# A change to a kernel

A Trainium2 kernel in raw Bass for eight cores. Each change is traced through the code before it is run; then its result is given, and at the end why.

## The inputs

From the reference program:

~~~python
kernel_name = 'mk_audio_tower_d1_tok_audfeat512_r4_d1e34b'
~~~

The reference program's inputs, by name, type and shape, before any split over the cores:

~~~text
x: float32 [32, 256, 23]
L0_tok_W: float32 [128, 115]
L0_tok_b: float32 [128]
L0_tok_gamma: float32 [128]
L0_tok_beta: float32 [128]
L0_attn_W_dq: float32 [128, 64]
L0_attn_W_uq: float32 [64, 128]
L0_attn_W_qr: float32 [64, 16]
L0_attn_W_dkv: float32 [128, 85]
L0_attn_W_ukv: float32 [85, 256]
L0_attn_W_kr: float32 [128, 16]
L0_attn_W_o: float32 [128, 128]
L0_attn_q_ln_g: float32 [64]
L0_attn_q_ln_b: float32 [64]
L0_attn_kv_ln_g: float32 [85]
L0_attn_kv_ln_b: float32 [85]
L0_ffn_gw1: float32 [128, 64]
L0_ffn_gb1: float32 [64]
L0_ffn_gw2: float32 [64, 8]
L0_ffn_gb2: float32 [8]
L0_ffn_we1: float32 [8, 128, 256]
L0_ffn_be1: float32 [8, 256]
L0_ffn_we2: float32 [8, 256, 128]
L0_ffn_be2: float32 [8, 128]
~~~

## The kernel

This version passes the check below. Parts that the changes do not touch are left out, as marked.

~~~python
from contextlib import ExitStack
import numpy as np
import concourse.bass as bass
from concourse import mybir
F32 = mybir.dt.float32
F32R = mybir.dt.float32r
BF16 = mybir.dt.bfloat16
ALU = mybir.AluOpType
ACT = mybir.ActivationFunctionType
AX = mybir.AxisListType
CORES = 8
B_ALL, T_IN, D_IN = 32, 256, 23
B = B_ALL // CORES
CTX = 5
T = T_IN - (CTX - 1)
# ... lines 16 to 18 left out
D = 128
N_TOK = B * T
CH = 2 * T
N_CH = N_TOK // CH
CONV_CH = B_ALL * T // CH
CT = CH // TILE
HEADS, DH, R = 8, 16, 2
DQ = DH + R
Q_PROJ, KV_PROJ = D // 2, 2 * D // 3
ROT = HEADS * R
EXPERTS, HID = 8, 256
# ... lines 30 to 33 left out
PROJ_W = 3 * D + 4 * ROT
STAT_W = D + Q_PROJ + KV_PROJ + 1
FRAME_PARTS = (1, 1, 2, 3, 3, 3, 3)
RING = 3
# ... lines 38 to 44 stand in the diff
PREPARED = 10
# ... lines 46 to 54 stand in the diff
    views, at = {}, 0
    for name, rows, cols in pack:
        views[name] = tile[0:rows, at:at + cols]
        at += cols
    return views
def wait(eng, sem, value):
    if value > 0:
        eng.wait_ge(sem, value)
def build(nc, A, out):
    ctx = ExitStack()
    with ctx:
        def sb(name, shape, dt=F32, where=ctx):
            return where.enter_context(nc.sbuf_tensor(name, shape, dt))
        def sem(name):
            return ctx.enter_context(nc.semaphore(name))
        h = sb("h", [D, N_TOK])
        pack = sb("pack", [128, width(PACK)])
        ffn_pack = sb("ffn_pack", [128, width(FFN_PACK)])
        token_pack = sb("token_pack", [TILE, width(TOKEN_PACK)])
        conv_in = sb("conv_in", [128, D + 3])
# ... lines 75 to 81 stand in the diff
        w1_hi = sb("w1_hi", [D, EXPERTS * HID], F32R)
        w1_lo = sb("w1_lo", [D, EXPERTS * HID], F32R)
        w2_hi = sb("w2_hi", [D, EXPERTS * HID], F32R)
        w2_lo = sb("w2_lo", [D, EXPERTS * HID], F32R)
# ... lines 86 to 109 left out
        rt = [sb(f"rt{i}", [TILE, CT, EXPERTS]) for i in range(6)]
        rs = sb("rs", [TILE, 6, CT])
        cat = sb("cat", [TILE, CT, 2 * EXPERTS], F32R)
        comb_t = [sb(f"comb_t{c}", [2 * EXPERTS, CH], F32R) for c in range(N_CH)]
# ... lines 114 to 121 stand in the diff
        stack = [sb(f"stack{i}", [128, 2, 4, T], F32R) for i in range(2)]
        neg_max = [sb(f"neg_max{i}", [TILE, 2, 2, 4]) for i in range(2)]
        neg_max_t = [sb(f"neg_max_t{i}", [HEADS, T], F32R) for i in range(2)]
        sq2 = sb("sq2", [TILE, CT, D])
# ... lines 126 to 132 stand in the diff
            yk_t = sb("yk_t", [KV_PROJ, D], where=raw_mem)
            wq_g = sb("wq_g", [Q_PROJ, D + 2 * ROT], where=raw_mem)
            wk_g = sb("wk_g", [KV_PROJ, 2 * D], where=raw_mem)
        act_f = [sb(f"act_f{i}", [D, 2, CH]) for i in range(2)]
        act_hi = [sb(f"act_hi{i}", [D, 2, CH], F32R) for i in range(2)]
        act_lo = [sb(f"act_lo{i}", [D, 2, CH], F32R) for i in range(2)]
        with ExitStack() as conv_mem:
            def cb(name, shape, dt=F32):
                return sb(name, shape, dt, conv_mem)
            frames = cb("frames", [K_PAD, B_ALL * T])
            relu_own = cb("relu_own", [D, N_TOK])
            relu_other = [cb(f"relu_other{i}", [D, CH]) for i in range(RING)]
# ... lines 145 to 155 left out
        o_feat = sb("o_feat", [D, T])
        with ExitStack() as square_mem:
            squares = sb("squares", [TILE, 2 * B, STAT_W], where=square_mem)
        stack.append(sb("stack2", [128, 2, 4, T], F32R))
# ... lines 160 to 166 stand in the diff
        eye_bf, mask = masks[:, 0, :], masks[:, 1:5, :]
        ps = ctx.enter_context(nc.psum_tensor("ps", [128, 8, 512], F32))
        def bank(k, rows, cols, at=0):
            return ps[0:rows, k, at:at + cols]
        def spread_bank(n):
            return BC if n < EXPERTS else BC + n % 2
        TR = 0
# ... lines 174 to 194 stand in the diff
            return relu_own[:, c * CH:c * CH + CH] if c < N_CH else relu_other[c % RING][:, :]
        def group_tiles(g):
            return slice(2 * GROUPS[g][0], 2 * GROUPS[g][1])
        def group(x, g):
            return x[:, GROUPS[g][0] * T:GROUPS[g][1] * T]
        def chunk(x, c):
            return x[:, c * CH:c * CH + CH]
        block = ctx.enter_context(nc.Block())
        @block.sync
        def _(sp):
            at = 0
            for n, s_part_in in zip(FRAME_PARTS, s_frames):
                cols = slice(at * CH, (at + n) * CH)
                sp.dma_start(frames[:, cols], A["frames"][:, cols]).then_inc(s_part_in, 16)
                at += n
            sp.dma_start(pick_raw[:, :, :], A["pick"]).then_inc(s_pick, 16)
            sp.dma_start(token_pack[:, :], A["token_pack"]).then_inc(s_token, 16)
            sp.dma_start(masks[:, :, :], A["masks"]).then_inc(s_masks, 16)
            sp.dma_start(w1_raw[:, :], A["we1"]).then_inc(s_raw1, 16)
            sp.dma_start(w2_raw[:, :], A["we2"]).then_inc(s_raw2, 16)
            sp.dma_start(ffn_pack[:, :], A["ffn_pack"]).then_inc(s_ffn_in, 16)
            for b in range(B):
                p = b % 2
                sp.wait_ge(s_mt_out, b + 1)
                for half in range(2):
                    row = SLOT * half + STACK
                    sp.dma_start(stack[b % 3][row:row + 1, 0, :, :].bitcast(F32),
                                 neg_max_t[p][4 * half:4 * half + 4, :].bitcast(F32)).then_inc(s_m_dma[p], 16)
            for c in range(N_CH):
# ... lines 224 to 230 stand in the diff
        @block.gpsimd
        def _(pool):
            pool.memset(held[:, :], 0.0)
            pool.memset(cell[:, 0:1], 0.0).then_inc(s_cell, 1)
            pool.memset(cell[:, 1:2], 1.0).then_inc(s_cell, 1)
# ... lines 236 to 240 left out
            pool.wait_ge(s_cell, 2)
            pool.wait_ge(s_pool_c, 3)
            for b in range(2):
                for side in range(2):
                    fill = cell[:, side:side + 1].rearrange("p (a b c) -> p a b c", a=1, b=1)
                    pool.tensor_copy(slots[b][:, :, side, :, STACK:],
                                     fill.to_broadcast([TILE, 2, HEADS, SLOT - STACK])).then_inc(s_pool_c, 1)
# ... lines 248 to 269 left out
            def split_weights(k):
# ... lines 271 to 275 left out
                cols = slice(k % W_PIECES * n, k % W_PIECES * n + n)
                pool.tensor_copy(hi[:, cols], raw[:, cols]).then_inc(s_wsplit, 1)
                pool.wait_ge(s_wsplit, 2 * k + 1)
                pool.tensor_tensor(lo[:, cols], raw[:, cols], hi[:, cols].bitcast(F32), ALU.subtract)\
                    .then_inc(s_wsplit, 1)
            def rotate(b):
# ... lines 282 to 284 left out
                pool.tensor_tensor(ra, ra, trig, ALU.mult).then_inc(s_pool, 1)
                pool.wait_ge(s_pool, b + 1)
                rr = rope[q][:, :, :, :, :].rearrange("p t s a (h r) -> p (t s) a h r", r=R)
                pool.tensor_tensor(x_tok[q][:, :, :, :, DH:].rearrange("p t s h r -> p (t s) h r"),
                                   rr[:, :, 0], rr[:, :, 1], ALU.add).then_inc(s_rope, 1)
            def causal(b, parts):
                p = b % 2
                for k in parts:
                    units, t = ((2, p1[p][:, :, :, :]), (4, p0[p][:, 0:2, :, 0:TILE]), (6, p0[p][:, 2:4, :, 0:TILE]))[k]
                    wait(pool, s_masked, 3 * b + k)
# ... lines 295 to 317 left out
            rotate(1)
            for k in range(8, 11):
                split_weights(k)
            pool.wait_ge(s_ffn_in, 16)
# ... lines 322 to 327 stand in the diff
                if i >= 2:
                    causal(i - 2, (2,))
                split_weights(9 + 2 * i)
                if i + 1 < B:
                    split_weights(10 + 2 * i)
                causal(i - 1, (0, 1))
# ... lines 334 to 357 stand in the diff
            act.dma_start(conv_in[:, :], A["conv_in"]).then_inc(s_conv_in, 16)
            act.dma_start(pack[:, :], A["pack"]).then_inc(s_pack, 16)
            act.wait_ge(s_cell, 2)
            act.activation(warm[:, 0:1], cell[:, 1:2], ACT.Sqrt)
            act.wait_ge(s_conv_in, 16)
            for c in range(CONV_CH):
# ... lines 364 to 366 left out
                act.activation(relu_out(c), bank(c % 4, D, CH), ACT.Relu, bias=conv_bias).then_inc(s_relu, 1)
# ... lines 368 to 375 left out
            act.activation(stat_hi[:, :], bank(4, D, STAT_W), ACT.Identity).then_inc(s_fold_hi, 1)
            act.wait_ge(s_fold, 3)
            act.activation(proj_hi[:, :], bank(5, D, PROJ_W), ACT.Identity).then_inc(s_fold_hi, 1)
# ... lines 379 to 381 left out
            for g in range(len(GROUPS)):
                act.activation(group(hs_hi, g), group(relu_own, g), ACT.Identity, scale=vecs[:, 8:9],
                               bias=vecs[:, 9:10]).then_inc(s_hs_hi, 1)
# ... lines 385 to 392 left out
            def slots_high(b):
# ... lines 394 to 396 left out
                wait(act, s_tr, 4 * (b - 1))
                if b == 0:
                    act.wait_ge(s_pool_c, 3 + 4 + B)
# ... lines 400 to 416 left out
            def exp(b, u):
                half, k = u % 2, u // 2
# ... lines 419 to 424 left out
            def values_out(b):
                act.wait_ge(s_pv, b + 1)
                wait(act, s_ot, b)
                act.activation(o_sb[:, :, :], bank(M0, D, 2 * T).rearrange("p (a b) -> p a b", a=2), ACT.Identity)\
                    .then_inc(s_o_out, 1)
            def feat_out(b):
                act.wait_ge(s_nt, b + 1)
                wait(act, s_wo, b)
                act.activation(o_feat[:, :], bank(M1, D, T), ACT.Identity).then_inc(s_nt_out, 1)
            def gate_square(c):
                act.wait_ge(s_cen, c + 1)
                act.activation(sq2[:, :, :], bank(G[c], TILE, 4 * D).rearrange("p (a b) -> p a b", a=4), ACT.Square,
                               scale=float(D ** -0.5)).then_inc(s_sq2, 1)
            def gate_high(c):
                act.wait_ge(s_xt, c + 1)
                act.activation(chunk(xh, c), bank(G[c], D, CH), ACT.Identity).then_inc(s_xh, 1)
            def gate_relu(c):
                act.wait_ge(s_gate, c + 1)
                wait(act, s_logit, c)
                act.activation(gh[0:64, :], bank(G[c], 64, CH), ACT.Relu, bias=gb1).then_inc(s_gh, 1)
            def router_exp(c):
                act.wait_ge(s_router, R_END * c + R_EXP)
                act.activation(rt[0][:, :, :], rt[1][:, :, :], ACT.Exp).then_inc(s_rexp, 1)
            def router_tanh(c):
                act.wait_ge(s_router, R_END * c + R_DIFF)
                act.activation(rs[:, 4, :], rs[:, 3, :], ACT.Tanh, scale=0.5).then_inc(s_rexp, 1)
            def combine_out(c):
                act.wait_ge(s_ct, c + 1)
                act.activation(comb_t[c][:, :], bank(G[c], 2 * EXPERTS, CH), ACT.Identity).then_inc(s_ct_out, 1)
# ... lines 454 to 506 left out
            def gelu(n):
                e, p = n % EXPERTS, n % 3
                wait(act, s_low0, n - 2)
                wait(act, s_low1, n - 2)
                for half in range(2):
# ... lines 512 to 545 stand in the diff
            count = {}
            def link(ins, s=s_prep):
                count[s] = count.get(s, 0) + 1
                ins.then_inc(s, 1)
# ... lines 550 to 556 left out
            V.tensor_reduce(vecs[:, 11:12], wdq, AX.X, ALU.add).then_inc(s_rowsum, 1)
            V.tensor_reduce(vecs[:, 13:14], wdkv[:, 0:KV_PROJ], AX.X, ALU.add).then_inc(s_rowsum, 1)
            for c in range(CONV_CH):
                dve.wait_ge(s_relu, c + 1)
                V.bn_stats(bn[:, c, :], relu_out(c)).then_inc(s_bn, 1)
                if c == FOLD + 1:
                    dve.wait_ge(s_fold, 1)
                    V.tensor_copy(yq_t[:, :], bank(6, Q_PROJ, D)).then_inc(s_fold_lo, 1)
                    V.tensor_copy(yk_t[:, :], bank(6, KV_PROJ, D, D)).then_inc(s_fold_lo, 1)
# ... lines 566 to 571 left out
            V.tensor_scalar(v, var, EPS, None, ALU.add).then_inc(s_bn, 1)
            V.tensor_scalar(neg, mean, -1.0, None, ALU.mult).then_inc(s_prep, 1)
# ... lines 574 to 579 left out
            V.tensor_tensor(gr, r, gamma, ALU.mult).then_inc(s_prep, 1)
# ... lines 581 to 584 left out
            V.scalar_tensor_tensor(vecs[:, 9:10], vecs[:, 8:9], neg, beta, op0=ALU.mult, op1=ALU.add).then_inc(s_bn, 1)
# ... lines 586 to 646 left out
            def neg_maximum(b, u):
                half, k = u % 2, u // 2
# ... lines 649 to 653 left out
                V.tensor_reduce(dst, src, AX.X, ALU.max, negate=True).then_inc(s_max, 1)
            def normalise(b):
                dve.wait_ge(s_ot, b + 1)
                wait(dve, s_nt, b)
                o = bank(M1, TILE, 512).rearrange("p (a c) -> p a c", c=32)
                V.reciprocal(o_rec[:, :, :], o[:, :, DH:DH + 1]).then_inc(s_rec, 1)
                dve.wait_ge(s_rec, b + 1)
                V.tensor_tensor(o_tok[:, :, :].rearrange("p t (a d) -> p (t a) d", d=DH), o[:, :, 0:DH],
                                o_rec[:, :, :].to_broadcast([TILE, 16, DH]), ALU.mult).then_inc(s_o_norm, 1)
            def residual(b):
                dve.wait_ge(s_wo, b + 1)
                hb = h[:, b * T:(b + 1) * T]
                V.scalar_tensor_tensor(hb, bank(M0, D, T), o_bias[:, :], hb, op0=ALU.add, op1=ALU.add)\
                    .then_inc(s_resid, 1)
            def gate_var(c):
                dve.wait_ge(s_sq2, c + 1)
                V.tensor_reduce(st2[:, 0, :], sq2[:, :, :], AX.X, ALU.add).then_inc(s_chain2, 1)
                dve.wait_ge(s_chain2, 4 * c + 1)
                V.tensor_scalar(st2[:, 3, :], st2[:, 0, :], EPS, None, ALU.add).then_inc(s_var2, 1)
            def gate_rstd(c):
                r, w, v = (st2[:, k, :] for k in (1, 2, 3))
                dve.wait_ge(s_pow, c + 1)
                V.tensor_tensor(w, r, r, ALU.mult).then_inc(s_chain2, 1)
                dve.wait_ge(s_chain2, 4 * c + 2)
                V.scalar_tensor_tensor(w, w, -0.5, v, op0=ALU.mult, op1=ALU.mult).then_inc(s_chain2, 1)
                dve.wait_ge(s_chain2, 4 * c + 3)
                V.scalar_tensor_tensor(r, w, 1.5, r, op0=ALU.add, op1=ALU.mult).then_inc(s_chain2, 1)
            def gate_norm(c):
                dve.wait_ge(s_chain2, 4 * c + 4)
                wait(dve, s_xt, c)
                V.tensor_tensor(xn[:, :, :], bank(G[c], TILE, 4 * D).rearrange("p (a b) -> p a b", a=4),
                                st2[:, 1, :].rearrange("p (a b) -> p a b", b=1).to_broadcast([TILE, CT, D]),
                                ALU.mult).then_inc(s_xn, 1)
# ... lines 687 to 690 left out
            def router(c, ops):
                shape = [TILE, CT, EXPERTS]
                logits = bank(G[c], TILE, CT * EXPERTS).rearrange("p (t e) -> p t e", e=EXPERTS)
                t = [x[:, :, :] for x in rt]
                r = [rs[:, k, :] for k in range(6)]
                ranks = rank.rearrange("p (a e) -> p a e", a=1).to_broadcast(shape)
# ... lines 697 to 704 stand in the diff
                        return V.tensor_tensor(sel, sel, ranks, ALU.mult)
                    if k == 3:
                        return V.tensor_reduce(tmp, sel, AX.X, ALU.max)
                    return V.tensor_tensor(sel, sel, over(tmp), ALU.is_equal)
                for k in ops:
                    if k == 0:
                        dve.wait_ge(s_logit, c + 1)
                        op = V.tensor_reduce(r[0], logits, AX.X, ALU.max)
                    else:
                        dve.wait_ge(s_router, R_END * c + k)
                    if k == 1:
# ... lines 716 to 735 stand in the diff
                        op = V.tensor_scalar(r[2], r[4], 0.5, 0.5, ALU.mult, ALU.add)
                    elif k == 19:
                        op = V.tensor_tensor(t[0], t[3], over(r[1]), ALU.mult)
                    elif k == 20:
                        op = V.tensor_tensor(t[1], t[5], over(r[2]), ALU.mult)
                    elif k == 21:
                        op = V.tensor_tensor(t[2], t[0], t[1], ALU.add)
                    elif k == 22:
                        wait(dve, s_ct, c)
# ... lines 745 to 793 left out
            residual(B - 3)
            gate_var(0)
            gate_rstd(0)
            gate_norm(0)
            gate_low(0)
# ... lines 799 to 867 stand in the diff
            def three(dst, w_hi, w_lo, x_hi, x_lo, first=True, last=True):
                mm(dst, w_hi, x_hi, start=first, stop=False)
                mm(dst, w_hi, x_lo, start=False, stop=False)
                return mm(dst, w_lo, x_hi, start=False, stop=last)
            def fold():
# ... lines 873 to 886 left out
                mm(bank(7, D, 1, 300), wk_raw[:, D:], kv_gb[:, 1:2], start=True, stop=True).then_inc(s_fold, 1)
# ... lines 888 to 894 left out
            for c in range(CONV_CH):
                if c in first_of:
                    pe.wait_ge(first_of[c], 16)
                wait(pe, s_relu, c - 3)
                mm(bank(c % 4, D, CH), conv_w, chunk(frames, c), start=True, stop=True).then_inc(s_conv, 1)
                if c == FOLD:
                    pe.wait_ge(s_prepared, PREPARED)
                    mm(bank(6, Q_PROJ, D), wdq, centre, start=True, stop=True)
                    mm(bank(6, KV_PROJ, D, D), wdkv[:, 0:KV_PROJ], centre, start=True, stop=True).then_inc(s_fold, 1)
            fold()
            keep_warm(WARM[5], M0)
            def stat(g):
# ... lines 907 to 909 left out
                for j in range(tiles.start, tiles.stop):
                    t = slice(j * TILE, (j + 1) * TILE)
                    last = three(bank(j, TILE, STAT_W), hs_hi[:, t], hs_lo[:, t], stat_hi[:, :], stat_lo[:, :])
                last.then_inc(s_stat, 1)
            def project(b):
# ... lines 915 to 920 left out
                for t in range(2):
                    tt = slice(b * T + t * TILE, b * T + (t + 1) * TILE)
                    last = three(bank(Y[b] + t, TILE, PROJ_W), hs_hi[:, tt], hs_lo[:, tt], proj_hi[:, :], proj_lo[:, :])
                last.then_inc(s_proj, 1)
            def to_stack(b, k):
# ... lines 926 to 931 left out
                for t in range(2):
                    wait(pe, (s_tr_act, s_tr_dve)[t], 2 * b + k)
                    for j in range(4):
                        src = slots[b % 2][:, t, 1 - k, 2 * j:2 * j + 2, :].rearrange("p h d -> p (h d)")
                        last = mm(bank(TR + t, D, TILE, j * TILE), src, eye_r[:, :], start=True, stop=True)
                    last.then_inc(s_tr, 1)
            def score(b, u):
                half, k, st = u % 2, u // 2, stack[b % 3]
# ... lines 940 to 961 left out
            def score_t(b, u):
                half, k, st = u % 2, u // 2, stack[b % 3]
# ... lines 964 to 970 left out
                if k == 0:
                    dst = bank(P + half, TILE, 4 * TILE).rearrange("p (a b) -> p a b", a=4)
                    for j in range(4):
                        last = mm(dst[:, j], st[rows, 1, j, TILE:], st[rows, 0, j, TILE:], start=True, stop=True)
                else:
                    dst = bank(P + half, TILE, 2 * T).rearrange("p (a b) -> p a b", a=2)
                    for j in range(2):
                        m = 2 * k - 2 + j
                        last = mm(dst[:, j], st[rows, 1, m, 0:TILE], st[rows, 0, m, :], start=True, stop=True)
                last.then_inc(s_st, 1)
            def max_t(b):
                pe.wait_ge(s_max, 6 * b + 6)
                for t in range(2):
                    last = nc.tensor.transpose(bank(S, HEADS, TILE, t * TILE),
# ... lines 985 to 987 left out
            def values(b):
# ... lines 989 to 996 left out
                for g in range(2):
# ... lines 998 to 1000 left out
                    for j in range(4):
                        last = mm(o[32 * j:32 * j + 32, g, TILE:], v_ones[b][:, 1, 4 * g + j, :],
                                  p1[q][:, j, g, :], start=False, stop=True, skip_group_check=True)
                last.then_inc(s_pv, 1)
            def values_t(b):
# ... lines 1006 to 1008 left out
                for t in range(2):
                    for g in range(2):
                        last = nc.tensor.transpose(bank(M1, TILE, D, (2 * t + g) * D),
                                                   o_sb[:, g, t * TILE:t * TILE + TILE], eye)
                last.then_inc(s_ot, 1)
            def normed_t(b):
                pe.wait_ge(s_o_norm, b + 1)
                for t in range(2):
                    last = nc.tensor.transpose(bank(M1, D, TILE, t * TILE), o_tok[:, t, :], eye[0:TILE, 0:TILE])
                last.then_inc(s_nt, 1)
            def output(b):
                pe.wait_ge(s_nt_out, b + 1)
                mm(bank(M0, D, T), wo_t, o_feat[:, :], start=True, stop=True).then_inc(s_wo, 1)
            def gate_centre(c):
                pe.wait_ge(s_resid, 2 * c + 2)
                if c == 0:
                    pe.wait_ge(s_tr_act, 2 * B)
                    pe.wait_ge(s_tr_dve, 2 * B)
                for j in range(CT):
                    t = slice(c * CH + j * TILE, c * CH + (j + 1) * TILE)
                    last = mm(bank(G[c], TILE, D, j * D), h[:, t], centre, start=True, stop=True)
                last.then_inc(s_cen, 1)
            def gate_t(c):
                pe.wait_ge(s_xn, c + 1)
                for j in range(CT):
                    last = nc.tensor.transpose(bank(G[c], D, TILE, j * TILE), xn[:, j, :], eye[0:TILE, 0:TILE])
                last.then_inc(s_xt, 1)
            def gate(c):
                pe.wait_ge(s_xl, c + 1)
                if c == 0:
                    pe.wait_ge(s_gsplit, 2)
                three(bank(G[c], 64, CH), gw1_hi[:, :], gw1_lo[:, :], chunk(xh, c), chunk(xl, c)).then_inc(s_gate, 1)
            def logits(c):
                pe.wait_ge(s_gh, c + 1)
                for j in range(CT):
                    last = mm(bank(G[c], TILE, EXPERTS, EXPERTS * j), gh[:, j * TILE:j * TILE + TILE], gw2,
                              start=True, stop=True)
                last.then_inc(s_logit, 1)
            def combine_t(c):
                pe.wait_ge(s_router, R_END * (c + 1))
                for j in range(CT):
                    last = mm(bank(G[c], 2 * EXPERTS, TILE, j * TILE), cat[:, j, :], eye_r[:, :], start=True, stop=True)
                last.then_inc(s_ct, 1)
            def up(n):
                c, e = divmod(n, EXPERTS)
                if n < 2:
                    pe.wait_ge(*((s_mt_out, B), (s_exp, 6 * B))[n])
                    pe.wait_ge(s_wsplit, 4 * W_PIECES)
                for half in range(2):
                    wait(pe, s_gelu, 2 * (n - 2) + half + 1)
                    cols = slice(e * HID + half * D, e * HID + half * D + D)
                    three(bank(UP + 2 * (n % 2) + half, D, CH), w1_hi[:, cols], w1_lo[:, cols],
                          chunk(xh, c), chunk(xl, c)).then_inc(s_up, 1)
            def spread(n):
                c, e = divmod(n, EXPERTS)
# ... lines 1064 to 1081 stand in the diff
            project(0)
            keep_warm(WARM[0], M1)
            stat(1)
            pe.wait_ge(s_v, 1)
# ... lines 1086 to 1092 left out
            for i in range(B - 1):
# ... lines 1094 to 1130 left out
                if i == 0:
                    pe.wait_ge(s_fold_lo, 7)
                    mm(bank(M0, D, 1, 300), wo_t, v_bias[:, :], start=True, stop=True).then_inc(s_fold, 1)
# ... lines 1134 to 1153 left out
            pe.wait_ge(s_mt_out, B)
# ... lines 1155 to 1165 left out
            up(0)
            output(z - 1)
            up(1)
            values(z)
# ... lines 1170 to 1198 stand in the diff
    return np.concatenate([np.pad(arrays[n], ((0, rows - arrays[n].shape[0]), (0, cols - arrays[n].shape[1])))
                           for n, _, cols in pack], 1)
def kernel(**inputs):
# ... lines 1202 to 1210 left out
    one_of = np.eye(EXPERTS, dtype=np.float32)
    common = {
        "conv_in": np.concatenate([np.pad(a["L0_tok_W"].T, ((0, D - K_IN), (0, 0))),
                                   np.stack([a["L0_tok_b"], a["L0_tok_gamma"], a["L0_tok_beta"]], 1)], 1),
        "pack": packed(PACK, {
            "wdq": t["W_dq"], "wdkv": t["W_dkv"], "wkr": t["W_kr"],
            "wo_t": t["W_o"].T.reshape(4, 2, DH, D).transpose(1, 0, 2, 3).reshape(D, D),
            "eye": np.eye(128, dtype=np.float32), "centre": (np.eye(D) - 1.0 / D).astype(np.float32),
            "wq_raw": np.concatenate([t["W_uq"], t["W_qr"]], 1),
            "wk_raw": np.concatenate([t["W_ukv"][:, :D], t["W_ukv"][:, D:].reshape(KV_PROJ, 4, 2, DH)
# ... lines 1221 to 1233 stand in the diff
    common = {f"in_{n}_dram": np.ascontiguousarray(v) for n, v in common.items()}
    frames = np.concatenate([a["x"][:, i:i + T].transpose(2, 0, 1) for i in range(CTX)]
                            + [np.zeros((K_PAD - K_IN, B_ALL, T), np.float32)], 0)
    per_core = []
    for core in range(CORES):
# ... lines 1239 to 1247 left out
~~~

## The check

Each version is built for the chip and then run in the instruction-level simulator with its race detector on. The run must end, and the outputs must be finite and agree with the reference within bounds. A version can fail by a data race, a semaphore race, a deadlock, NaN or inf, wrong values, a read of memory that it has not written, or a refusal by the build. The simulator fills memory that was never written with NaN and refuses most reads of bytes that still belong to an earlier tile.

## Change 1, to the kernel above

~~~diff
--- before.py
+++ after.py
@@ -38,7 +38,7 @@
 FOLD = 10
 W_PIECES = 8
 UNITS = N_CH * EXPERTS
-LAG = 3
+LAG = 4
 GROUPS = ((0, 1), (1, B))
 WARM = (8, 5, 8, 3, 8, 11, 6, 8, 8, 4)
 BUSY = {"slots": 1, "stack": 0, "maxima": 2, "masked": 0, "values": 1, "row": 3}
@@ -46,9 +46,9 @@
 PACK = (("wdq", D, Q_PROJ), ("wdkv", D, KV_PROJ + 1), ("wkr", D, 2 * ROT), ("wo_t", D, D), ("eye", 128, 128),
         ("centre", D, D), ("wq_raw", Q_PROJ, D + 2 * ROT), ("wk_raw", KV_PROJ, 2 * D), ("q_gb", Q_PROJ, 2),
         ("kv_gb", KV_PROJ, 2))
-FFN_PACK = (("be1", D, 2 * EXPERTS), ("be2", D, EXPERTS), ("gw1", D, 64), ("gb1", 64, 1), ("gw2", 65, EXPERTS))
+FFN_PACK = (("be1", D, 2 * EXPERTS), ("gw1", D, 64), ("gb1", 64, 1), ("gw2", 65, EXPERTS))
 TOKEN_PACK = (("trig", TILE, 2 * 4 * ROT), ("rank", TILE, EXPERTS))
-R_EXP, R_DIFF, R_END = 2, 17, 24
+R_EXP, R_DIFF, R_END = 2, 13, 24
 def width(pack):
     return sum(cols for _, _, cols in pack)
 def columns(tile, pack):
@@ -75,7 +75,8 @@
         masks = sb("masks", [TILE, 5, TILE], BF16)
         bkv_wide = sb("bkv_wide", [KV_PROJ, TILE])
         idle = sb("idle", [128, 512], BF16)
-        pick = sb("pick", [2 * EXPERTS, EXPERTS, D], F32R)
+        pick = sb("pick", [2 * EXPERTS, EXPERTS + 1, D], F32R)
+        be2_lo = sb("be2_lo", [2 * EXPERTS, D], F32R)
         vecs = sb("vecs", [D, 16])
         bn = sb("bn", [D, CONV_CH, 6])
         bn_mv = sb("bn_mv", [D, 2])
@@ -114,8 +115,6 @@
         st2 = sb("st2", [TILE, 4, CT])
         xn = sb("xn", [TILE, CT, D])
         gh = sb("gh", [65, CH])
-        part = [sb(f"part{i}", [D, CH]) for i in range(2)]
-        comb = [sb(f"comb{i}", [D, CH]) for i in range(2)]
         total = [sb(f"total{i}", [D, CH]) for i in range(N_CH)]
         x_tok = [sb(f"x_tok{i}", [TILE, 2, 2, HEADS, DQ]) for i in range(2)]
         rope = [sb(f"rope{i}", [TILE, 2, 2, 2, ROT]) for i in range(2)]
@@ -126,7 +125,7 @@
         with ExitStack() as raw_mem:
             w1_raw = sb("w1_raw", [D, EXPERTS * HID], where=raw_mem)
             w2_raw = sb("w2_raw", [D, EXPERTS * HID], where=raw_mem)
-            pick_raw = sb("pick_raw", [2 * EXPERTS, EXPERTS, D], where=raw_mem)
+            pick_raw = sb("pick_raw", [2 * EXPERTS, EXPERTS + 1, D], where=raw_mem)
             ones = sb("ones", [128, TILE], where=raw_mem)
             bq_wide = sb("bq_wide", [Q_PROJ, TILE], where=raw_mem)
             yq_t = sb("yq_t", [Q_PROJ, D], where=raw_mem)
@@ -160,7 +159,7 @@
         W, F, K = columns(pack, PACK), columns(ffn_pack, FFN_PACK), columns(token_pack, TOKEN_PACK)
         wdq, wdkv, wkr, wo_t, eye, centre = (W[n] for n in ("wdq", "wdkv", "wkr", "wo_t", "eye", "centre"))
         wq_raw, wk_raw, q_gb, kv_gb = (W[n] for n in ("wq_raw", "wk_raw", "q_gb", "kv_gb"))
-        be1, be2, gw1, gb1, gw2 = (F[n] for n in ("be1", "be2", "gw1", "gb1", "gw2"))
+        be1, gw1, gb1, gw2 = (F[n] for n in ("be1", "gw1", "gb1", "gw2"))
         trig, rank = K["trig"], K["rank"]
         conv_w = conv_in[0:K_PAD, 0:D]
         conv_bias, gamma, beta = (conv_in[:, D + k:D + k + 1] for k in range(3))
@@ -174,21 +173,22 @@
         Y = (0, 4, 0, 0)
         S, P, M0, M1 = 2, 4, 6, 7
         G = (0, 1)
-        BC, UP, DOWN = 0, 2, 6
+        BC, UP = 0, 2
+        DOWN = (7, 6)
         (s_conv_in, s_pack, s_token, s_masks, s_ffn_in, s_pick, s_raw1, s_raw2, s_pool_c, s_idle, s_rowsum, s_wide, s_prepared, s_prep, s_fold, s_fold_hi,
          s_fold_lo, s_conv, s_relu, s_bn, s_normed, s_normed1, s_hs_hi, s_hs_lo, s_hs_lo1, s_stat, s_square, s_proj,
          s_scaled, s_x, s_pool, s_rope, s_slot_hi, s_slot_lo, s_tr, s_tr_act, s_tr_dve, s_score, s_max, s_mt, s_mt_out,
          s_m_dma0, s_m_dma1, s_st, s_exp, s_masked, s_v, s_pv, s_o_out, s_ot, s_rec, s_o_norm, s_nt, s_nt_out, s_wo,
          s_resid, s_cen, s_sq2, s_chain2, s_var2, s_pow, s_root, s_varis, s_xn, s_xt, s_xh, s_xl, s_gate, s_gh, s_logit, s_router, s_rexp,
-         s_ct, s_ct_out, s_bc, s_bc_out, s_up, s_gelu, s_high0, s_high1, s_low0, s_low1, s_down, s_part, s_total, s_out0, s_out1, s_wsplit,
-         s_gsplit, s_picked, s_cell) = (sem(n) for n in (
+         s_ct, s_ct_out, s_bc, s_up, s_gelu, s_high0, s_high1, s_low0, s_low1, s_down, s_weighed, s_total, s_out0, s_out1, s_wsplit,
+         s_gsplit, s_picked, s_be2, s_cell) = (sem(n) for n in (
             "s_conv_in s_pack s_token s_masks s_ffn_in s_pick s_raw1 s_raw2 s_pool_c s_idle s_rowsum s_wide s_prepared s_prep s_fold s_fold_hi "
             "s_fold_lo s_conv s_relu s_bn s_normed s_normed1 s_hs_hi s_hs_lo s_hs_lo1 s_stat s_square s_proj "
             "s_scaled s_x s_pool s_rope s_slot_hi s_slot_lo s_tr s_tr_act s_tr_dve s_score s_max s_mt s_mt_out "
             "s_m_dma0 s_m_dma1 s_st s_exp s_masked s_v s_pv s_o_out s_ot s_rec s_o_norm s_nt s_nt_out s_wo "
             "s_resid s_cen s_sq2 s_chain2 s_var2 s_pow s_root s_varis s_xn s_xt s_xh s_xl s_gate s_gh s_logit s_router s_rexp "
-            "s_ct s_ct_out s_bc s_bc_out s_up s_gelu s_high0 s_high1 s_low0 s_low1 s_down s_part s_total s_out0 s_out1 s_wsplit "
-            "s_gsplit s_picked s_cell").split())
+            "s_ct s_ct_out s_bc s_up s_gelu s_high0 s_high1 s_low0 s_low1 s_down s_weighed s_total s_out0 s_out1 s_wsplit "
+            "s_gsplit s_picked s_be2 s_cell").split())
         s_frames = [sem(f"s_frames{k}") for k in range(len(FRAME_PARTS))]
         s_m_dma, s_out = (s_m_dma0, s_m_dma1), (s_out0, s_out1)
         def relu_out(c):
@@ -224,7 +224,7 @@
                 halves = 1 + c // (N_CH - 1)
                 for k in range(halves):
                     cols = slice(k * CH // halves, (k + 1) * CH // halves)
-                    sp.wait_ge(s_total, EXPERTS * (c + 1) + k)
+                    sp.wait_ge(s_total, 1 + c + k)
                     sp.dma_start(chunk(out, c)[:, cols], total[c][:, cols]).then_inc(s_out[c], 16)
             for c in range(N_CH):
                 sp.wait_ge(s_out[c], 16 * (1 + c // (N_CH - 1)))
@@ -322,6 +322,9 @@
             pool.tensor_copy(gw1_hi[:, :], gw1).then_inc(s_gsplit, 1)
             pool.wait_ge(s_gsplit, 1)
             pool.tensor_tensor(gw1_lo[:, :], gw1, gw1_hi[:, :].bitcast(F32), ALU.subtract).then_inc(s_gsplit, 1)
+            pool.wait_ge(s_picked, 1)
+            pool.tensor_tensor(be2_lo[:, :], pick_raw[:, EXPERTS, :], pick[:, EXPERTS, :].bitcast(F32), ALU.subtract)\
+                .then_inc(s_be2, 1)
             for i in range(1, B):
                 if i + 1 < B:
                     rotate(i + 1)
@@ -334,24 +337,14 @@
             gate_power(0)
             causal(B - 2, (2,))
             causal(B - 1, (0, 1, 2))
-            def add(n):
-                c, e = divmod(n, EXPERTS)
-                pool.wait_ge(s_part, n + 1)
-                if e:
-                    pool.wait_ge(s_total, n)
-                acc = total[c][:, :] if e else chunk(h, c)
-                pool.tensor_tensor(total[c][:, :], acc, part[n % 2][:, :], ALU.add).then_inc(s_total, 1)
             def low(n):
                 p = n % 3
                 pool.wait_ge(s_high0, n + 1)
                 pool.tensor_tensor(act_lo[p][:, 0, :], act_f[p][:, 0, :], act_hi[p][:, 0, :].bitcast(F32),
                                    ALU.subtract).then_inc(s_low0, 1)
-            for n in range(UNITS + LAG - 1):
-                if n > LAG:
-                    add(n - LAG - 1)
-                if n < UNITS:
-                    low(n)
-                if n == 3:
+            for n in range(UNITS):
+                low(n)
+                if n == 1:
                     gate_power(1)
         @block.scalar
         def _(act):
@@ -512,34 +505,37 @@
                     act.wait_ge(s_up, 2 * n + half + 1)
                     act.activation(act_f[p][:, half, :], bank(UP + 2 * (n % 2) + half, D, CH), ACT.Gelu,
                                    bias=be1[:, 2 * e + half:2 * e + half + 1]).then_inc(s_gelu, 1)
-            def spread_out(n):
-                act.wait_ge(s_bc, n + 1)
-                wait(act, s_part, n - 1)
-                act.activation(comb[n % 2][:, :], bank(spread_bank(n), D, CH), ACT.Identity).then_inc(s_bc_out, 1)
-            for n in range(UNITS + LAG + 1):
-                if n > LAG:
-                    spread_out(n - LAG - 1)
-                if n == 2:
-                    router_tanh(0)
-                if n < UNITS:
-                    gelu(n)
-                if n == 1:
-                    values_out(z)
-                if n == 2:
-                    feat_out(z)
+            def high(n):
+                p = n % 3
+                act.wait_ge(s_weighed, n + 1)
+                wait(act, s_down, n - 2)
+                for half in range(2):
+                    act.activation(act_hi[p][:, half, :], act_f[p][:, half, :], ACT.Identity)\
+                        .then_inc((s_high0, s_high1)[half], 1)
+            gelu(0)
+            gelu(1)
+            values_out(z)
+            router_tanh(0)
+            gelu(2)
+            combine_out(0)
+            feat_out(z)
+            high(0)
+            high(1)
+            gate_square(1)
+            for n in range(3, UNITS):
+                gelu(n)
+                if n == 8:
+                    combine_out(1)
+                high(n - 1)
                 if n == 3:
-                    combine_out(0)
-                    gate_square(1)
+                    gate_high(1)
+                if n == 4:
+                    gate_relu(1)
                 if n == 5:
-                    gate_high(1)
-                if n == 6:
-                    gate_relu(1)
+                    router_exp(1)
                 if n == 7:
-                    router_exp(1)
-                if n == 9:
                     router_tanh(1)
-                if n == EXPERTS + LAG:
-                    combine_out(1)
+            high(UNITS - 1)
         @block.vector
         def _(dve):
             V = nc.vector
@@ -697,8 +693,6 @@
                 def over(v):
                     return v.rearrange("p (t a) -> p t a", a=1).to_broadcast(shape)
                 def first_largest(k, v, top, sel, tmp):
-                    if k == 0:
-                        return V.tensor_reduce(top, v, AX.X, ALU.max)
                     if k == 1:
                         return V.tensor_tensor(sel, v, over(top), ALU.is_equal)
                     if k == 2:
@@ -716,20 +710,24 @@
                         op = V.tensor_tensor(t[1], logits, over(r[0]), ALU.subtract)
                     elif k == R_EXP:
                         dve.wait_ge(s_rexp, 2 * c + 1)
-                        op = V.tensor_reduce(r[1], t[0], AX.X, ALU.add)
+                        op = V.tensor_reduce(r[0], t[0], AX.X, ALU.max)
                     elif k == 3:
-                        op = V.reciprocal(r[2], r[1])
-                    elif k == 4:
-                        op = V.tensor_tensor(t[2], t[0], over(r[2]), ALU.mult)
-                    elif 5 <= k < 10:
-                        op = first_largest(k - 5, t[2], r[0], t[3], r[1])
+                        op = V.tensor_reduce(r[2], t[0], AX.X, ALU.add)
+                    elif 4 <= k < 8:
+                        op = first_largest(k - 3, t[0], r[0], t[3], r[1])
+                    elif k == 8:
+                        op = V.scalar_tensor_tensor(t[4], t[3], -2.0, t[0], op0=ALU.mult, op1=ALU.add)
+                    elif k == 9:
+                        op = V.reciprocal(r[5], r[2])
                     elif k == 10:
-                        op = V.scalar_tensor_tensor(t[4], t[3], -2.0, t[2], op0=ALU.mult, op1=ALU.add)
-                    elif 11 <= k < 16:
-                        op = first_largest(k - 11, t[4], r[2], t[5], r[1])
-                    elif k == 16:
+                        op = V.tensor_reduce(r[2], t[4], AX.X, ALU.max)
+                    elif k == 11:
                         op = V.tensor_tensor(r[3], r[2], r[0], ALU.subtract)
-                    elif k == R_DIFF:
+                    elif k == R_DIFF - 1:
+                        op = V.tensor_tensor(r[3], r[3], r[5], ALU.mult)
+                    elif R_DIFF <= k < R_DIFF + 4:
+                        op = first_largest(k - R_DIFF + 1, t[4], r[2], t[5], r[1])
+                    elif k == 17:
                         dve.wait_ge(s_rexp, 2 * c + 2)
                         op = V.tensor_scalar(r[1], r[4], -0.5, 0.5, ALU.mult, ALU.add)
                     elif k == 18:
@@ -799,69 +797,47 @@
             normalise(B - 2)
             router(0, range(R_EXP))
             residual(B - 2)
-            router(0, range(R_EXP, 5))
-            def high(n, half):
+            def weigh(n):
                 p = n % 3
-                if half == 0:
-                    wait(dve, s_down, n - 2)
-                dve.wait_ge(s_gelu, 2 * n + half + 1)
-                V.tensor_copy(act_hi[p][:, half, :], act_f[p][:, half, :]).then_inc((s_high0, s_high1)[half], 1)
+                dve.wait_ge(s_gelu, 2 * n + 2)
+                dve.wait_ge(s_bc, n + 1)
+                share = bank(spread_bank(n), D, CH).rearrange("p (a b) -> p a b", a=1).to_broadcast([D, 2, CH])
+                V.tensor_tensor(act_f[p][:, :, :], act_f[p][:, :, :], share, ALU.mult).then_inc(s_weighed, 1)
             def low(n):
                 p = n % 3
                 dve.wait_ge(s_high1, n + 1)
                 V.tensor_tensor(act_lo[p][:, 1, :], act_f[p][:, 1, :], act_hi[p][:, 1, :].bitcast(F32),
                                 ALU.subtract).then_inc(s_low1, 1)
-            def weigh(n):
-                e = n % EXPERTS
-                dve.wait_ge(s_down, n + 1)
-                dve.wait_ge(s_bc_out, n + 1)
-                wait(dve, s_total, n - 1)
-                V.scalar_tensor_tensor(part[n % 2][:, :], bank(DOWN + (n + 1) % 2, D, CH), be2[:, e:e + 1], comb[n % 2][:, :],
-                                       op0=ALU.add, op1=ALU.mult).then_inc(s_part, 1)
-            def add_share(n):
-                c, halves = n // EXPERTS, 1 + (n == UNITS - 1)
-                dve.wait_ge(s_part, n + 1)
-                dve.wait_ge(s_total, n)
+            def finish(c):
+                halves = 1 + c // (N_CH - 1)
+                dve.wait_ge(s_resid, B)
+                dve.wait_ge(s_down, EXPERTS * (c + 1))
                 for k in range(halves):
                     cols = slice(k * CH // halves, (k + 1) * CH // halves)
-                    V.tensor_tensor(total[c][:, cols], total[c][:, cols], part[n % 2][:, cols], ALU.add)\
+                    V.tensor_tensor(total[c][:, cols], bank(DOWN[c], D, CH)[:, cols], chunk(h, c)[:, cols], ALU.add)\
                         .then_inc(s_total, 1)
-            finish = {(0, 1): (5, 6, 7), (0, 2): (8, 9, 10), (0, 3): (11, 12, 13), (1, 1): (14, 15, 16),
-                      (2, 1): (17, 18), (2, 2): (19, 20), (2, 3): (21, 22, 23)}
-            route = {(6, 3): (0, 1), (7, 0): (2,), (7, 1): (3, 4), (7, 2): (5, 6), (7, 3): (7,), (8, 0): (8,),
-                     (8, 1): (9, 10), (8, 2): (11, 12), (8, 3): (13,), (9, 0): (14, 15, 16), (9, 2): (17, 18),
-                     (9, 3): (19, 20), (10, 0): (21, 22), (10, 1): (23,)}
-            for n in range(UNITS + LAG + 1):
-                if LAG < n != UNITS:
-                    weigh(n - LAG - 1)
-                if n >= UNITS + LAG - 1:
-                    add_share(n - LAG - 1)
-                router(1, route.get((n, 0), ()))
-                if n < UNITS:
-                    high(n, 0)
-                router(0, finish.get((n, 1), ()))
-                router(1, route.get((n, 1), ()))
-                if n < UNITS:
-                    high(n, 1)
-                if n == UNITS - 1:
-                    weigh(n - LAG)
+            router(0, range(R_EXP, R_END))
+            normalise(z)
+            weigh(0)
+            weigh(1)
+            residual(z)
+            low(0)
+            gate_var(1)
+            weigh(2)
+            gate_rstd(1)
+            low(1)
+            gate_norm(1)
+            route = {4: range(R_EXP), 5: range(R_EXP, 10), 6: range(10, 17), 7: range(17, R_END)}
+            for n in range(3, UNITS):
+                weigh(n)
+                low(n - 1)
                 if n == 3:
-                    gate_var(1)
-                if n == 4:
-                    gate_rstd(1)
-                    gate_norm(1)
-                if n == 5:
                     gate_low(1)
-                router(0, finish.get((n, 2), ()))
-                router(1, route.get((n, 2), ()))
-                if n < UNITS:
-                    low(n)
-                if n == 1:
-                    normalise(z)
-                if n == 2:
-                    residual(z)
-                router(0, finish.get((n, 3), ()))
-                router(1, route.get((n, 3), ()))
+                router(1, route.get(n, ()))
+                if n == EXPERTS + 3:
+                    finish(0)
+            low(UNITS - 1)
+            finish(1)
         @block.tensor
         def _(pe):
             mm = nc.tensor.matmul
@@ -1064,18 +1040,22 @@
                 pe.wait_ge(s_ct_out, c + 1)
                 if n == 0:
                     pe.wait_ge(s_picked, 1)
-                wait(pe, s_bc_out, n if n <= EXPERTS else n - 1)
+                wait(pe, s_weighed, n if n <= EXPERTS else n - 1)
                 mm(bank(spread_bank(n), D, CH), pick[:, e, :], comb_t[c][:, :], start=True, stop=True).then_inc(s_bc, 1)
+            def bias(c):
+                pe.wait_ge(s_be2, 1)
+                pe.wait_ge(s_ct_out, c + 1)
+                pe.wait_ge(*((s_nt_out, B), (s_resid, B))[c])
+                mm(bank(DOWN[c], D, CH), pick[:, EXPERTS, :], comb_t[c][:, :], start=True, stop=False)
+                mm(bank(DOWN[c], D, CH), be2_lo[:, :], comb_t[c][:, :], start=False, stop=False)
             def down(n):
-                e = n % EXPERTS
-                wait(pe, s_part, n - 1)
-                if n < 2:
-                    pe.wait_ge(*((s_nt_out, B), (s_resid, B))[n])
+                c, e = divmod(n, EXPERTS)
                 for half in range(2):
                     pe.wait_ge((s_low0, s_low1)[half], n + 1)
                     cols = slice(e * HID + half * D, e * HID + half * D + D)
-                    last = three(bank(DOWN + (n + 1) % 2, D, CH), w2_hi[:, cols], w2_lo[:, cols],
-                                 act_hi[n % 3][:, half, :], act_lo[n % 3][:, half, :], half == 0, half == 1)
+                    last = three(bank(DOWN[c], D, CH), w2_hi[:, cols], w2_lo[:, cols],
+                                 act_hi[n % 3][:, half, :], act_lo[n % 3][:, half, :],
+                                 False, e == EXPERTS - 1 and half == 1)
                 last.then_inc(s_down, 1)
             pe.wait_ge(s_relu, CONV_CH)
             stat(0)
@@ -1170,29 +1150,30 @@
             up(2)
             values_t(z)
             up(3)
+            combine_t(0)
+            spread(0)
             normed_t(z)
-            for n in range(LAG, UNITS + LAG):
-                if n == 8:
+            spread(1)
+            output(z)
+            spread(2)
+            for n in range(UNITS):
+                if n + LAG < UNITS:
+                    up(n + LAG)
+                if n == 0:
+                    gate_centre(1)
+                if n == 1:
+                    gate_t(1)
+                if n == 2:
+                    gate(1)
+                if n == 5:
+                    combine_t(1)
+                if n % EXPERTS == 0:
+                    bias(n // EXPERTS)
+                down(n)
+                if n + 3 < UNITS:
+                    spread(n + 3)
+                if n == 2:
                     logits(1)
-                if LAG < n < UNITS:
-                    up(n)
-                if n == 4:
-                    combine_t(0)
-                    gate_centre(1)
-                    spread(0)
-                if n == 6:
-                    gate_t(1)
-                if n == 7:
-                    gate(1)
-                if n - LAG > EXPERTS:
-                    spread(n - LAG)
-                down(n - LAG)
-                if n == LAG:
-                    output(z)
-                if n == EXPERTS + LAG:
-                    combine_t(1)
-                if 0 < n - LAG <= EXPERTS:
-                    spread(n - LAG)
 def packed(pack, arrays):
     rows = max(r for _, r, _ in pack)
     rows = 128 if rows > TILE else rows
@@ -1221,13 +1202,15 @@
                                       .transpose(0, 2, 1, 3).reshape(KV_PROJ, D)], 1),
             "q_gb": np.stack([t["q_ln_g"], t["q_ln_b"]], 1), "kv_gb": np.stack([t["kv_ln_g"], t["kv_ln_b"]], 1)}),
         "ffn_pack": packed(FFN_PACK, {
-            "be1": f["be1"].reshape(EXPERTS, 2, D).transpose(2, 0, 1).reshape(D, 2 * EXPERTS), "be2": f["be2"].T,
+            "be1": f["be1"].reshape(EXPERTS, 2, D).transpose(2, 0, 1).reshape(D, 2 * EXPERTS),
             "gw1": f["gw1"], "gb1": f["gb1"][:, None], "gw2": np.concatenate([f["gw2"], f["gb2"][None]], 0)}),
         "token_pack": packed(TOKEN_PACK, {
             "trig": np.concatenate([cos, sin, cos, sin], 2).reshape(TILE, 2 * 4 * ROT).astype(np.float32),
             "rank": np.broadcast_to(np.arange(EXPERTS, 0, -1), (TILE, EXPERTS)).astype(np.float32)}),
         "masks": np.stack([np.eye(TILE)] + [tri] * 4, 1).astype(ml_dtypes.bfloat16),
-        "pick": np.broadcast_to(np.concatenate([one_of, one_of], 0)[:, :, None], (2 * EXPERTS, EXPERTS, D)),
+        "pick": np.concatenate([np.broadcast_to(np.concatenate([one_of, one_of], 0)[:, :, None],
+                                                (2 * EXPERTS, EXPERTS, D)),
+                                np.concatenate([f["be2"], f["be2"]], 0)[:, None, :]], 1),
         "we1": f["we1"].transpose(1, 0, 2).reshape(D, EXPERTS * HID),
         "we2": f["we2"].reshape(EXPERTS, 2, D, D).transpose(2, 0, 1, 3).reshape(D, EXPERTS * HID),
     }
~~~

### Trace

1. The diff hunk by hunk.
   - `LAG` goes 3→4. `FFN_PACK` loses `be2`. `R_DIFF` goes 17→13.
   - `pick` gains a ninth row. `be2_lo` is new.
   - `part` and `comb` go.
   - `pick_raw` gains a ninth row inside `raw_mem`.
   - `DOWN = (7, 6)` is now per chunk. `s_bc_out` and `s_part` go; `s_weighed` and `s_be2` come.
   - SP waits `s_total` at `1 + c + k`.
   - Pool adds `be2_lo`, drops `add`, and keeps `low`.
   - ACT takes `high`, drops `spread_out`, and has a new order.
   - The router is renumbered.
   - DVE has `weigh` in place on `act_f`, plus `finish` and a new order.
   - PE has `bias`, accumulating `down`, and a new order.
   - The host packs `be2` into `pick`.

2. Router numbering. Is each register read before it is replaced?
   - Op 2 puts max(exp) in r0, op 3 the sum in r2, and ops 4 to 7 call `first_largest` 1 to 4.
   - Op 8 builds t4, and op 9 reads r2 into r5. Only then does op 10 overwrite r2.
   - Op 11 takes r2−r0 and op 12 scales it by r5. ACT's tanh waits `24c + 13`, so ops 0 to 12 are complete.
   - Ops 13 to 16 use r1 as scratch before op 17 writes it. `rs` has 6 columns, so r5 is inside it.
   - The selection uses unnormalised exponentials, whose order is that of the probabilities. The top entry becomes 1−2 = −1 in t4, below every positive one. The numbers agree.

3. Algebra of the expert sum. `weigh` multiplies both gelu halves by the share, so `down` accumulates share·W2·gelu. `bias` adds `pick[:, EXPERTS, :]` and `be2_lo` against the 16 rows of `comb_t`. Those rows are high and low shares, and `be2` is repeated for both. The result is be2·share.

   For c = 0, `bias` starts bank 7 with `start=True`, and the later matmuls have start False. Bank 7's last reader is `feat_out(3)`, covered by `s_nt_out` 4. Bank 6 for c = 1 waits `s_resid` 4. No other group opens in either bank afterwards.

4. Can the first trips deadlock?
   - ACT runs gelu 0, gelu 1, `values_out(3)`, tanh(0), gelu 2, then `combine_out(0)`. PE runs up 2, `values_t`, up 3 (gelu 1 suffices), `combine_t(0)`, `spread(0)`.
   - DVE finishes router(0) after tanh, then `normalise(3)`, then `weigh(0)` on `s_gelu` 2 and `s_bc` 1. `spread(1)` waits `s_weighed` 1.
   - `normed_t` precedes it, then `feat_out(3)`, `output(3)`, `residual(3)`.
   - `gate_centre(1)` follows up 4, which needs gelu 2. ACT's `gate_square(1)` comes after high 1. DVE's `gate_var(1)` follows `residual(3)`. No cycle appears.

5. Middle and last trips.
   - PE trip 2 runs up 6 (gelu 4), gate(1), down 2, spread 5 (`s_weighed` 5), logits(1). ACT trip 4 runs gelu 4, high 3 (`s_down` 1), `gate_relu(1)`.
   - PE trip 5 needs `s_router` 48 for `combine_t(1)`. DVE produces it on trip 7, after weigh 7 (up 7 came on PE trip 3, spread 7 on trip 4) and after ACT's tanh(1).
   - `spread(8)` needs `combine_out(1)`, placed after gelu 8. That needs up 8 from trip 4 and low 5.
   - `finish(0)` gives `s_total` 1, and `finish(1)` gives 2 and 3. SP waits for 1, 2 and 3.

6. Buffer reuse. `gelu(3)` rewrites `act_f[0]` after `s_low0` and `s_low1` reach 1, so weigh 0, high 0 and both lows are over. `high(3)` rewrites `act_hi[0]` after `s_down` 1. The lows wait on `high`, which carries the same protection to `act_lo`. `spread(1)` overwrites bank 0 only after weigh 0. These are ordered.

7. Operand legality. `weigh` reads one PSUM operand and one SBUF operand. The Trainium skill, in its PSUM page, allows VectorE one tensor from PSUM. Pool's `be2_lo` uses SBUF only and waits `s_picked`. The copy that fills `pick` is left out; if it covers the full tensor, row 8 is written.

8. Memory layout: `pick_raw` grows in the middle of `raw_mem`, whose space is handed to `act_f`, `act_hi` and `act_lo` when it closes. Does the raw area still end before `frames`? Bytes per partition, from the area's base, with T = 252 and TILE = 126:
   - Before the change: w1_raw 8192, w2_raw 8192, pick_raw 4096, ones 504, bq_wide 504, yq_t 512, yk_t 512, wq_g 160·4 = 640, wk_g 1024. The sum is 24176, or 24192 if each 504 is padded to 512.
   - The six act buffers: 6·(2·504·4) = 6·4032 = 24192. `frames`, the next allocation, therefore began at 24192, at or past the end of `wk_g`.
   - After the change: `pick_raw` is 9·128·4 = 4608, so the raw area ends at 24688 or 24704. The act buffers still end at 24192.
   
   The last 496 or 512 bytes of `wk_g` now lie on the first 124 or 128 columns of `frames`, on partitions 0 to 84. All allocations between the two are printed, so no hidden buffer separates them.

9. Are the accesses to those bytes ordered?
   - SP's first instruction writes `frames[:, 0:504]` by DMA with no wait before it. PE's conv for c = 0 reads it after that DMA's semaphore.
   - The writer of `wk_g` is in left-out lines. By name it is a scaled copy of `wk_raw`, which arrives on ACT's independent `pack` DMA. PE waits `s_prepared` 10 at conv chunk 10, which suggests preparation runs beside the early convs.
   - Before this change nothing in that preparation had to wait for `frames` or for `conv`, because the bytes were disjoint. No hunk adds such a wait.
   - If the write precedes the frame DMA, the value weights in `wk_g` are damaged. If it comes between the DMA and the first conv, the frames are. Either way, with no semaphore between them, the pair is a race. Only a writer ordered behind the first conv, for example after `s_relu` or `s_conv`, would be safe, and that line is not visible.

10. Other effects of the shift. `pick_raw` now spans 16384 to 20992, over `act_lo[0]` and `act_lo[1]`. Pool's new read of it comes before the causal masks that lead to `values(3)`, ACT's `values_out(3)` and later the first `high`. The DVE writes of `act_lo` are therefore far downstream. Total space shrinks: `part` and `comb` free 8064 bytes against about 1 KiB added.

11. Weighing. The schedule, router and algebra hold. The fault found is the overlap of `wk_g` with `frames`, created by 512 extra bytes in a layout that had at most 16 to spare. The forecast is a data race early in the run. The remaining doubt is where the unseen `wk_g` writer stands.

Verdict before the run: it fails with a data race (chance of passing: 24 in 100).

### Result

The version failed with a data race.

~~~text
RaceCondition: Single-core race (core 0)
WRITE(wk_g) without proper synchronization with prior op READ(frames) which is PE instruction #7, but this WRITE is only synchronized with PE instructions through #0.
Prior Instruction I-1153 :  PE Matmult wait:S[s_frames0]>=16 out=[dt.float32@ps_set:[[4096, 128], [1, 504]]] in=[dt.float32@frames_set:[[8064, 120], [1, 504]], dt.float32@conv_in_set:[[131, 120], [1, 128]]] start_tensor_calc=True stop_tensor_calc=True tile_size=(128, 128) tile_position=(0, 0)  update:S[s_conv]++1
Current Instruction I-124 :  PL TensorScalarPtr wait:S[s_prepared]>=9 out=[dt.float32@wk_g_set:[[256, 85], [1, 256]]] in=[dt.float32@pack_set+726:[[986, 85], [1, 256]], dt.float32@pack_set+984:[[986, 85], [1, 1]]] op0=AluOpType.mult reverse0=False op1=AluOpType.bypass reverse1=False apply_transpose=False is_tensor_scalar_addr=False is_scalar_tensor_tensor=False is_tensor_tensor_scan=False negate_second_output=False  update:S[s_prepared]++1
~~~

## Trying a fix

Steps 8 and 9 found it: Pool's write of `wk_g` (I-124, 85 partitions by 256 columns) overlaps `frames`, read by PE's conv (I-1153), and is ordered only through PE #0, not #7. Moving the 512-byte `yq_t` before `raw_mem` offsets the ninth `pick_raw` row exactly.

~~~diff
--- before.py
+++ after.py
@@ -123,4 +123,5 @@
         neg_max_t = [sb(f"neg_max_t{i}", [HEADS, T], F32R) for i in range(2)]
         sq2 = sb("sq2", [TILE, CT, D])
+        yq_t = sb("yq_t", [Q_PROJ, D])
         with ExitStack() as raw_mem:
             w1_raw = sb("w1_raw", [D, EXPERTS * HID], where=raw_mem)
@@ -129,5 +130,4 @@
             ones = sb("ones", [128, TILE], where=raw_mem)
             bq_wide = sb("bq_wide", [Q_PROJ, TILE], where=raw_mem)
-            yq_t = sb("yq_t", [Q_PROJ, D], where=raw_mem)
             yk_t = sb("yk_t", [KV_PROJ, D], where=raw_mem)
             wq_g = sb("wq_g", [Q_PROJ, D + 2 * ROT], where=raw_mem)
~~~

The raw area returns to 24176 or 24192 bytes, so `wk_g` ends no later than `frames` begins, as before the change. The 512 bytes that stay allocated fit in the 8064 freed with `part` and `comb`. The shifted `ones` and `bq_wide` still lie under act buffers written much later. The remaining risk is a second fault hidden by this early race, in the new expert schedule or in the unseen copy that fills `pick`. Chance of passing: 80 in 100.

The patched version passed the check.

The pass confirms that `wk_g` again ends no later than `frames` begins, and it showed no second fault; the patched version was not run on a chip. The patch cures the fault by placement and adds no wait. It gives up the reuse of 512 bytes by the act buffers. The margin is still 16 bytes or none, and no other printed scope needs mending.

## Why change 1 failed

The deciding rule comes from the message: a write needs synchronization with another engine's earlier read of the same bytes. In the kernel before change 1, placement alone protected these lines, because the raw area ended at or before the first byte of the next buffer and no semaphore was needed between the two.

A chip would be exposed too, though this is not run: the Trainium skill's overview calls unsynchronised concurrent access to the same memory a real hazard. Depending on timing, either the frames or the value weights in `wk_g` could be overwritten.

The trace in hindsight. The forecast before the first run was right. Step 8 decided it by adding up the raw area, and step 9 supplied the missing order.

Step 9 inferred the `wk_g` writer from left-out lines. The message settles it: Pool multiplies `pack` from column 726, which is `wk_raw` (566 + 160), by column 984, the first of `kv_gb`. Its printed wait is `s_prepared` 9, and the detector found no order behind the first conv.

Step 7 left open whether the unseen copy fills row 8 of `pick`. The patched version passes with that code untouched, which settles it for the simulator. The same pass supports the router, schedule and accumulation checks in steps 2 to 6.

To carry over. When a buffer grows inside a scope whose space later allocations reuse, add up the scope in bytes against the buffers laid over it. If the scope now reaches past them, check that the accesses to whatever lies there are ordered with those to the last buffers of the scope.
